# Windowed and neighbourhood attention, routed expert layers, retention, and a binary network

A Trainium2 kernel in raw Bass, and a series of changes to it. Each change is traced through the code, then its result is given.

The kernel keeps 16384 tokens in the residual buffer `h` and runs one instruction stream per engine, ordered against the other engines only by semaphores; `times` raises a negative integer count to zero and adds one to the count it is given. A first phase walks 32 tiles of 512 tokens through `pairs`: the tensor engine projects queries and keys, shifts keys, forms the products for the maxima, scores, values and the output projection. In this phase the vector engine applies the rotary terms, takes maxima, normalizes and writes the projected result plus its bias into rows, while the scalar engine copies keys and values out of PSUM and takes exponentials. Tile buffers such as `rot`, `k_tok` and `v_tok` alternate by parity, and the banks `T`, `J1`, `OT` and `AV` are shared in time between producers and readers. Later phases walk strips of 256 tokens through the neighbourhood attention and then, in a staggered pipeline, through the expert layers, the retention and the binary network.

## The inputs

The reference program's inputs, by name, type and shape:

~~~text
x: float32 [4, 64, 64, 64]
L0_tok_qkv_w: float32 [192, 64]
L0_tok_qkv_b: float32 [192]
L0_tok_proj_w: float32 [64, 64]
L0_tok_proj_b: float32 [64]
L0_attn_W_qkv: float32 [192, 64]
L0_attn_W_proj: float32 [64, 64]
L0_attn_b_proj: float32 [64]
L0_attn_temperature: float32 [1]
L0_ffn_route_id: int32 [64]
L0_ffn_Wi: float32 [128, 64]
L0_ffn_bi: float32 [128]
L0_ffn_Wr: float32 [2, 16, 128, 128]
L0_ffn_br: float32 [2, 16, 128]
L0_ffn_Ws: float32 [2, 1, 128, 128]
L0_ffn_bs: float32 [2, 1, 128]
L0_ffn_Wo: float32 [64, 128]
L0_ffn_bo: float32 [64]
L1_attn_Wqkv: float32 [64, 192]
L1_attn_bqkv: float32 [192]
L1_ffn_weight: float32 [1, 8, 64, 64]
L1_ffn_proj_w: float32 [8, 64]
L1_ffn_proj_b: float32 [8]
L1_ffn_scale: float32 [1, 1, 64]
~~~

## The kernel

This version passes the check below. Parts that the changes do not touch are left out, as marked.

~~~python
from contextlib import ExitStack
import numpy as np
import concourse.bass as bass
from concourse import mybir
F32 = mybir.dt.float32
BF16 = mybir.dt.bfloat16
I32 = mybir.dt.int32
ALU = mybir.AluOpType
ACT = mybir.ActivationFunctionType
AX = mybir.AxisListType
P = 128
B, H, W, C = 4, 64, 64, 64
NH, HD = 8, 8
TOK = B * H * W
TILES = TOK // P
WIN = 8
QP = 4
NQ = QP * QP
HALF = 3
KS = QP + 2 * HALF
NKL = KS * KS
NKT = WIN * WIN
NC = W // QP
GUARD = 16
EDGES = GUARD + HALF * W
FLAT = B * H * W + 2 * EDGES
LEAD = 5
EDGE = (C - 1, 0)
HOT = (0, 1)
BIG = 1.0e9
TINY = 2.0 ** -126
HID, NEXP, NLAY = 128, 16, 2
NG = 8
EPS = 1e-5
ALPHA = 0.99
STRIPS = H // QP
def head_rows():
    r = np.arange(P)
    return r // 32, r % 32 // HD, r % HD
def key_order():
    order = []
    for first, n in ((3, QP), (7, 3), (0, 3)):
        order += [r * KS + first + k for r in range(KS) for k in range(n)]
    return order
def shape_tables():
# ... lines 46 to 80 left out
    t["edge"] = np.tile(edge.reshape(STRIPS, 2, 8, NKL)[:, :, :, order].reshape(STRIPS, 2, 8 * NKL), (B, 1, 1))
# ... lines 82 to 91 left out
    t["decay_q"] = np.tile((ALPHA ** (i + 1) / np.sqrt(C))[None, :], (P, 2)).astype(np.float32)
# ... lines 93 to 104 left out
def build(nc, a, out):
    ctx = ExitStack()
    with ctx:
        def sb(name, shape, dt=F32):
            return ctx.enter_context(nc.sbuf_tensor(name, shape, dt))
        def sem(name):
            return ctx.enter_context(nc.semaphore(name))
        bank = {n: ctx.enter_context(nc.psum_tensor("ps_" + n, [P, 512], F32)) for n in ("T", "J1", "AV", "OT")}
        double = [ctx.enter_context(nc.psum_tensor("ps_D%d" % n, [P, 1024], F32)) for n in range(2)]
# ... lines 114 to 168 left out
        PARTS = 96
# ... lines 170 to 172 left out
        k_d = nc.dram_tensor("k_d", (C, FLAT), F32, kind="Internal").ap()
        v_d = nc.dram_tensor("v_d", (FLAT, C), F32, kind="Internal").ap()
        q_d = nc.dram_tensor("q_d", (NSTRIP, P, P), F32, kind="Internal").ap()
# ... lines 176 to 188 left out
        def named(prefix, *names):
            return {n: sem(prefix + "_" + n) for n in names}
        def times(count, most=None):
            if isinstance(count, int):
                return max(min(count, most) if most else count, 0) + 1
            return count + 1
        s_settled = sem("settled")
        def settle(eng):
            eng.sem_inc(s_settled, 1)
# ... lines 198 to 201 left out
        L = named("pre", "stats", "mv", "veps", "rstd", "xn", "xT_ps", "xT_sb", "kq_ps", "v_ps", "k_sb", "q_sb", "v_sb", "stored0", "stored1",
                  "padded", "biased")
        FF = named("ffn", "stats", "mv", "veps", "rstd", "xn", "xT_ps", "xT_sb", "w_in", "hid_ps", "hid_sb", "biased", "out_ps", "h_done")
        RT = named("ret", "stats", "mv", "veps", "rstd", "xn", "xT_ps", "xT_sb", "uv_ps", "ud", "v", "kd", "s_ps", "sd", "state", "out_ps", "h_done")
        BN = named("bin", "stats", "mv", "veps", "rstd", "xn", "xs", "g_ps", "gates", "x_ps", "xg", "x_in", "w_ps", "sign", "clip",
                   "y_part", "ysum", "y_ps", "ys", "y", "stored")
        CREDIT = 4
        def credited(count):
            return count + 1 + CREDIT
# ... lines 211 to 213 left out
        def top_half(ap):
            return ap.bitcast(BF16).rearrange("p (n e) -> p n e", e=2)[:, :, 1]
        s_loc, m_loc = [bank["S0"], bank["S1"]], [bank["J2"], bank["MX"]]
        def rows_of(x):
            return slice(C * x, C * (x + 1))
        def window(ab, p):
            w = 4 * ab + p
            return slice(w * NKT, (w + 1) * NKT)
        def inside(i):
            return i if not isinstance(i, int) or 0 <= i < NSTRIP else None
        def staggered(eng, strips):
            for j in range(8):
                strips(j, j % 2)
            with eng.Fori(8, NSTRIP - 2, 2) as j:
                strips(j, 0)
                strips(j + 1, 1)
            for j in range(NSTRIP - 2, NSTRIP + 7):
                strips(j, j % 2)
        def ring(n, par):
            return double[(n + par) % 2]
        def unit(k, par):
            return ring(k - 1 if k < 6 else k, par)
# ... lines 236 to 246 left out
        def ahead(j, par):
            i = j * 2 + par
            m = i + LEAD
            return m if not isinstance(i, int) or m < NSTRIP else None
        def made(j, par):
            i = j * 2 + par
            return min(i + LEAD + 1, NSTRIP) if isinstance(i, int) else i + LEAD + 1
        def pairs(eng, part, end=1):
            part(0, 0)
            part(0, 1)
            with eng.Fori(1, NT // 2 - end) as j:
                part(j, 0)
                part(j, 1)
            for j in range(NT // 2 - end, NT // 2):
                part(j, 0)
                part(j, 1)
        def after(j, par):
            return (j, 1) if par == 0 else (j + 1, 0)
        def before(j, par):
            return (j, 0) if par == 1 else (j - 1, 1)
        NT = TOK // 512
        NS = TOK // 256
        def value_rows(i, group):
            first, n = ((0, QP), (1, 3), (NC - 1, 3))[group]
            src = v_d[bass.ds(i * (QP * W) + GUARD + first, NC), :]
            return bass.AP(src.tensor, src.offset, [[W * C, KS], [NC * C, n], [1, NC * C]])
        def value_keys(par, group):
            at, n = ((0, QP), (QP * KS, 3), (7 * KS, 3))[group]
            return v_patch[at:at + KS * n, par, :, :].rearrange("k a c -> k (a c)")
# ... lines 276 to 291 left out
            def x_in(i, par):
                sp.wait_ge(T1["v_ps"], times(i - 1))
                sp.dma_start(xT[:, par, :], a["x"][bass.ds(i, 1), :, :].rearrange("a r n -> (a r) n")).then_inc(T1["x_in%d" % par], 16)
# ... lines 295 to 322 left out
            def stored(pair, par):
                sp.wait_ge(L["stored%d" % par], times((pair + 1) * 48))
# ... lines 325 to 332 left out
            def edge_in(i, par):
                sp.wait_ge(T2["scores"], credited((i - 1) * 2))
                settle(sp)
                sp.dma_start(key_rows[EDGE[0]:C + EDGE[1] + 1, par, :], a["edge"][bass.ds(i, 1), :, :].rearrange("a x n -> (a x) n")).then_inc(T2["edge_in%d" % par], 16)
            def front():
                store_rows(0, 0)
                store_rows(1, 1)
                sp.wait_ge(L["padded"], times(16 * 4))
                stored(0, 0)
                stored(0, 1)
                keys_in(0)
                store_rows(2, 0)
# ... lines 345 to 357 left out
            def weights_in(i):
                sp.wait_ge(FF["hid_sb"], times(i * 3))
                settle(sp)
                e = sp.value_load(route_x[0:1, bass.ds(i, 1)], min_val=0, max_val=NEXP)
                sp.dma_start(w_exp[:, :, :], experts[:, :, bass.ds(e, 1), :].rearrange("p l a n -> p l (a n)")).then_inc(FF["w_in"], 16)
            def store(i):
                sp.wait_ge(BN["y"], times(i + 1))
                settle(sp)
                sp.dma_start(o_v[:, bass.ds(i * 2, 2), :], yo[:, :, :]).then_inc(BN["stored"], 16)
            def spread_in(g, par):
                sp.wait_ge(BN["xg"], times(g + 1))
                sp.wait_ge(BN["w_ps"], times((g - 1) * 8))
                for part in range(3):
                    for n in range(4):
                        sp.dma_start(x_parts[par][32 * part:32 * (part + 1), 1024 * n:1024 * (n + 1)], xg[32 * n:32 * (n + 1), :]).then_inc(BN["x_in"], 16)
# ... lines 373 to 385 left out
        def _(gp):
# ... lines 387 to 410 left out
            def patches(buf):
                v = buf[:, :]
                near = bass.AP(v.tensor, v.offset + 8, [list(v.ap[0]), [1, 8], [NC, QP * KS]])
                far = bass.AP(v.tensor, v.offset + 9, [list(v.ap[0]), [1, 8], [NC - 2, 2], [W, KS], [NC, 3]])
                return near, far
            def inv_std(name, q, i):
                _, _, veps, rstd = ln_sb[name]
                gp.wait_ge(q["veps"], times(i + 1))
                gp.tensor_tensor(rstd[:, :], veps[:, :], minus_half[:, 0:veps.shape[1]], ALU.pow).then_inc(q["rstd"], 1)
            def norm_and_bias(m):
                inv_std("pre", L, m)
                bias_rows(m)
            def bias_rows(m):
                gp.wait_ge(L["xn"], times((m + 1) * 2))
                settle(gp)
                gp.tensor_tensor(h[:, bass.ds(m * 2, 2), :], h[:, bass.ds(m * 2, 2), :],
                                 bias2[:, :].rearrange("p (a c) -> p a c", a=1).broadcast_to((P, 2, C)), ALU.add).then_inc(L["biased"], 1)
            def strip_patches(i, par):
                gp.wait_ge(T2["q_in"], times((i + 1) * 16))
                gp.wait_ge(T2["scores"], credited((i - 1) * 2))
                settle(gp)
                gp.tensor_tensor(q_block[:, par, :].rearrange("c (p h q) -> c p h q", h=NH, q=NQ),
                                 q_st[:, :].rearrange("c (p a q) -> c p a q", a=1, q=NQ).broadcast_to((P, 8, NH, NQ)),
                                 q_mask[:, :].rearrange("c (a h e) -> c a h e", a=1, e=1).broadcast_to((P, 8, NH, NQ)),
                                 ALU.mult).then_inc(T2["q_block"], 1)
                gp.wait_ge(T2["k_in"], times((i + 1) * 32))
                settle(gp)
# ... lines 438 to 441 left out
            def front():
                for m in range(LEAD + 1):
                    norm_and_bias(m)
                gp.wait_ge(T1["scores"], times(NT))
                strip_patches(0, 0)
                strip_patches(1, 1)
# ... lines 448 to 477 left out
        def _(pe):
# ... lines 479 to 487 left out
            def tok_qk(i, pair, par):
                pe.wait_ge(T1["x_in%d" % par], times((pair + 1) * 16))
                pe.wait_ge(T1["rope_mul"], times(i * 2))
                pe.wait_ge(T1["k_sb"], times(i * 2))
                settle(pe)
                pe.matmul(bank["T"][:, :], w_qk[0:C, :], xT[0:C, par, :], start=True, stop=True)
                pe.matmul(bank["J1"][:, :], w_qk[C:P, :], xT[C:P, par, :], start=True, stop=True).then_inc(T1["qk_ps"], 1)
            def tok_keys(i, par):
                pe.wait_ge(T1["rope"], times(i + 1))
                settle(pe)
                pe.matmul(bank["J1"][:, :], key_shift[:, :], rot[:, par, :], start=True, stop=True).then_inc(T1["k_ps"], 1)
            def tok_v(i, par):
                pe.wait_ge(T1["v_sb"], times(i * 4))
                pe.wait_ge(T1["h_done"], times(i - 2))
                settle(pe)
                for p in range(4):
                    for ab in range(2):
                        for e in range(2):
                            at = 256 + (p * 2 + ab) * 32
                            mm = pe.matmul(bank["OT"][rows_of(e), at:at + 32], xT[rows_of(e), par, window(ab, p)], w_v1[rows_of(e), 32 * e:32 * (e + 1)],
                                           start=True, stop=True)
                mm.then_inc(T1["v_ps"], 1)
            def tok_max(i, par, g):
                pe.wait_ge(T1["k_sb"], times((i + 1) * 2))
                pe.wait_ge(T1["exp_done"], times((i - 1) * 4 + 2 * g + 2))
                settle(pe)
                for p in range(4):
                    for ab in range(2):
                        for j in (2 * g, 2 * g + 1):
                            r = slice(32 * j, 32 * (j + 1))
                            mm = pe.matmul(s_tok[j][C * ab:C * (ab + 1), p * P:(p + 1) * P],
                                           top_half(rot[r, par, window(ab, p)]),
                                           top_half(k_tok[par][r, 4 * ab + p, :]),
                                           start=True, stop=True)
                mm.then_inc(T1["max_ps"], 1)
            def tok_top(i):
                pe.wait_ge(T1["max_done"], times((i + 1) * 4))
                settle(pe)
                pe.transpose(s_tok[3][:, 0:P], top1[:, :, :].rearrange("q j n -> q (j n)"), ident[:, :]).then_inc(T1["top_ps"], 1)
            def tok_scores(i, par):
                pe.wait_ge(T1["top_sb"], times(i + 1))
                settle(pe)
                for p in range(4):
# ... lines 531 to 533 left out
                    for ab in range(2):
                        at = slice((p * 2 + ab) * NKT, (p * 2 + ab + 1) * NKT)
                        for j in range(4):
                            r = slice(32 * j, 32 * (j + 1))
                            mm = pe.matmul(s_tok[j][:, at], k_tok[par][r, 4 * ab + p, :], rot[r, par, window(ab, p)], start=False, stop=ab == 1)
                mm.then_inc(T1["scores"], 1)
            def tok_values(i, par):
                pe.wait_ge(T1["exp_done"], times(i * 4 + 4))
                pe.wait_ge(T1["v_sb"], times((i + 1) * 4))
                pe.wait_ge(T1["attn_out"], times(i))
                settle(pe)
                for ab in range(2):
                    for j in range(4):
                        pe.matmul(bank["AV"][32 * j:32 * (j + 1), 256:512], ones_32[:, ab, :],
                                  prob1[:, j, :].rearrange("k (p s q) -> k s p q", p=4, s=2)[:, ab, :, :], start=ab == 0, stop=ab == 1)
                for p in range(4):
                    for ab in range(2):
                        for j in range(4):
                            at = slice((p * 2 + ab) * NKT, (p * 2 + ab + 1) * NKT)
                            mm = pe.matmul(bank["AV"][32 * j:32 * (j + 1), p * NKT:(p + 1) * NKT], v_tok[par][:, p, ab, j, :], prob1[:, j, at],
                                           start=ab == 0, stop=ab == 1)
                mm.then_inc(T1["av_done"], 1)
            def tok_project(i):
                pe.wait_ge(T1["attn_out"], times(i + 1))
                pe.wait_ge(T1["v_sb"], times((min(i + 3, NT) if isinstance(i, int) else i + 3) * 4))
                pe.wait_ge(T1["h_done"], times(i))
                settle(pe)
                for y in range(4):
                    for y2 in range(2):
                        for ab in range(2):
                            at = 32 * (2 * y2 + ab)
                            mm = pe.matmul(bank["OT"][at:at + 32, y * C:(y + 1) * C], aT1[:, 32 * (2 * y + y2):32 * (2 * y + y2 + 1)],
                                           w_p1_rows[:, ab, :], start=True, stop=True)
                mm.then_inc(T1["proj"], 1)
            def tok(j, par):
                i = j * 2 + par
                last = isinstance(i, int)
                more = not last or i + 1 < NT
                tok_top(i)
                if more:
                    tok_v(i + 1, 1 - par)
                tok_scores(i, par)
                if more:
                    tok_keys(i + 1, 1 - par)
                if not last or i:
                    tok_project(i - 1)
                if more:
                    tok_max(i + 1, 1 - par, 0)
                if not last or i + 2 < NT:
                    tok_qk(i + 2, j + 1, par)
                if more:
                    tok_max(i + 1, 1 - par, 1)
                tok_values(i, par)
            tok_qk(0, 0, 0)
            tok_keys(0, 0)
            tok_v(0, 0)
            tok_max(0, 0, 0)
            tok_max(0, 0, 1)
            tok_qk(1, 0, 1)
            pairs(pe, tok)
            tok_project(NT - 1)
            pe.wait_ge(s_later, 16 * NLATER)
            pe.wait_ge(s_const, NCONST)
            def pre_turn(m):
                pe.wait_ge(L["xn"], times((m + 1) * 2))
                pe.wait_ge(L["xT_sb"], times(m))
                settle(pe)
                for t in range(2):
                    mm = pe.transpose(bank["T"][0:C, 256 + t * P:256 + (t + 1) * P], xn[:, t, :], ident[:, :])
                mm.then_inc(L["xT_ps"], 1)
            def pre_values(m, par):
                pe.wait_ge(L["xT_sb"], times(m + 1))
                pe.wait_ge(L["v_sb"], times(m))
                settle(pe)
                for t in range(2):
                    mm = pe.matmul(bank["OT"][:, 256 + t * C:256 + (t + 1) * C], xnp[:, par, :].rearrange("c (n t) -> c t n", t=2)[:, t, :], w_v2[:, :], start=True, stop=True)
                mm.then_inc(L["v_ps"], 1)
            def pre_keys(m, par, added):
                pe.wait_ge(L["k_sb"], times(m))
                pe.wait_ge(L["q_sb"], times(m))
                pe.wait_ge(T2["h_done"], times(added))
                settle(pe)
                pe.matmul(bank["J1"][:, 256:512], w_kq2[:, :], xnp[:, par, :], start=True, stop=True).then_inc(L["kq_ps"], 1)
            def peak(j, par, g):
                i = j * 2 + par
# ... lines 619 to 633 left out
            def turn_maxima(i, turned):
                pe.wait_ge(L["xT_sb"], times(turned))
                pe.wait_ge(T2["max_done"], times((i + 1) * 4))
                pe.wait_ge(T2["negmax"], times(i))
                pe.transpose(bank["T"][:, 0:P], m_sb[:, :], ident[:, :]).then_inc(T2["maxT"], 1)
            def scores(j, par, g):
                i = j * 2 + par
                if g == 0:
# ... lines 642 to 644 left out
                for u in range(4):
# ... lines 646 to 649 left out
                    for x in range(2):
                        at = 4 * g + u
                        mm = pe.matmul(s_loc[x][0:NKL, u * P:(u + 1) * P], key_patch[rows_of(x), par, at * NKL:(at + 1) * NKL],
                                       q_block[rows_of(x), par, at * P:(at + 1) * P], start=False, stop=True)
                mm.then_inc(T2["scores"], 1)
            def values(j, par, g):
                i = j * 2 + par
                if g == 0:
                    pe.wait_ge(T2["v_in%d" % par], times((j + 1) * 48))
                    pe.wait_ge(T2["attn_out"], times(i))
                    pe.wait_ge(L["v_sb"], times(made(j, par)))
                pe.wait_ge(T2["exp_done"], times(i * 4 + 2 * g + 2))
                settle(pe)
# ... lines 663 to 677 left out
            def project(i, taken):
                pe.wait_ge(L["k_sb"], times(taken))
                pe.wait_ge(L["q_sb"], times(taken))
                pe.wait_ge(T2["attn_out"], times(i + 1))
# ... lines 682 to 724 left out
            def strips(j, par):
# ... lines 726 to 735 left out
                def signed(q, k):
                    if k == 1:
                        pe.wait_ge(BN["clip"], times(q + 1))
                    else:
                        pe.wait_ge(BN["sign"], times(q * 7 + (k if k else 1)))
# ... lines 741 to 777 left out
                if f is not None or g is not None:
# ... lines 779 to 784 left out
                    if f is not None:
                        pe.matmul(bank["J1"][:, 0:256], w_i[0:C, :], xfgT[0:C, :], start=True, stop=True).then_inc(FF["hid_ps"], 1)
                    if g is not None:
                        pe.matmul(bank["T"][:, 0:256], w_gate[C:P, :], xfgT[C:P, :], start=True, stop=True).then_inc(BN["g_ps"], 1)
# ... lines 789 to 798 left out
                if f is not None:
                    pe.wait_ge(FF["w_in"], times((f + 1) * 16))
                    pe.wait_ge(FF["hid_sb"], times(f * 3 + 1))
                    settle(pe)
                    pe.matmul(bank["J1"][:, 0:256], w_exp[:, 0, 0:HID], hidT[:, 0, :], start=True, stop=True).then_inc(FF["hid_ps"], 1)
                if q is not None:
                    signed(q, 2)
# ... lines 806 to 829 left out
                if f is not None:
                    pe.wait_ge(FF["hid_sb"], times(f * 3 + 2))
                    settle(pe)
                    pe.matmul(bank["J1"][:, 0:256], w_exp[:, 1, 0:HID], hidT[:, 1, :], start=True, stop=True).then_inc(FF["hid_ps"], 1)
                if g is not None:
                    if q is not None:
# ... lines 836 to 869 left out
                    pe.wait_ge(RT["state"], times((r + 1) * 2))
                    settle(pe)
                    for t in range(2):
                        pe.matmul(bank["OT"][:, 256 + t * C:256 + (t + 1) * C], sd3[:, t, :], v3[:, t, :], start=True, stop=False)
                        mm = pe.matmul(bank["OT"][:, 256 + t * C:256 + (t + 1) * C], ud3[:, t * P:(t + 1) * P], state[:, 2 * par + t, :], start=False, stop=True)
                    mm.then_inc(RT["out_ps"], 1)
                if n is not None:
                    if isinstance(n, int) and n == 0:
                        pe.wait_ge(s_placed, 13)
                        pe.wait_ge(s_clear, 2)
                    pe.wait_ge(BN["x_in"], times((n + 1) * 192))
                if q is not None:
                    signed(q, 6)
                if n is not None:
                    weights(0, 1 - par, ring(8, par))
            staggered(pe, strips)
        @block.scalar
        def _(act):
            act.wait_ge(s_w, 16 * NFIRST)
            act.wait_ge(s_const, NFIRST_CONST)
            act.activation(rstd_warm[:, :], ident[:, 0:1], ACT.Exp)
            def tok_keys(i, par):
                act.wait_ge(T1["k_ps"], times(i + 1))
                for e in range(2):
                    act.activation(k_tok[par][:, :, NKT * e:NKT * (e + 1)], bank["J1"][:, :].rearrange("r (w k) -> r w k", w=WIN), ACT.Copy, scale=head_row[:, e:e + 1]).then_inc(T1["k_sb"], 1)
            def tok_v(i, par):
                act.wait_ge(T1["v_ps"], times(i + 1))
                act.wait_ge(T1["av_done"], times(i - 1))
                for ab in range(2):
                    for e in range(2):
                        at = HD * (2 * e + ab)
                        act.activation(v_tok[par][rows_of(e), :, ab, :, at:at + HD],
                                       bank["OT"][rows_of(e), 256:512].rearrange("k (p s h d) -> k p s h d", p=4, s=2, d=HD)[:, :, ab, :, :], ACT.Copy).then_inc(T1["v_sb"], 1)
            def tok(j, par):
                i = j * 2 + par
                last = isinstance(i, int)
                act.wait_ge(T1["top_ps"], times(i + 1))
                act.activation(top1_T[:, :], s_tok[3][:, 0:P], ACT.Copy, scale=-1.0).then_inc(T1["top_sb"], 1)
                more = not last or i + 1 < NT
                if more:
                    tok_v(i + 1, 1 - par)
                act.wait_ge(T1["av_done"], times(i))
                act.wait_ge(T1["scores"], times(i + 1))
                for n in range(4):
                    if n == 2 and more:
                        tok_keys(i + 1, 1 - par)
                    act.activation(prob1[:, n, :], s_tok[n][:, :], ACT.Exp).then_inc(T1["exp_done"], 1)
            tok_keys(0, 0)
            tok_v(0, 0)
            pairs(act, tok)
            act.wait_ge(s_later, 16 * NLATER)
            act.wait_ge(s_const, NCONST)
            def pre_turned(m, par):
                act.wait_ge(L["xT_ps"], times(m + 1))
                act.wait_ge(L["kq_ps"], times(m - 1))
                act.activation(xnp[0:C, par, :].rearrange("c (r b q) -> c r b q", r=QP, b=QP),
                               bank["T"][0:C, 256:512].rearrange("c (r q b) -> c r b q", r=QP, b=QP), ACT.Copy).then_inc(L["xT_sb"], 1)
            def pre_values(m, pair, par):
                act.wait_ge(L["v_ps"], times(m + 1))
                act.wait_ge(L["stored%d" % par], times(pair * 48))
                act.activation(v_sb[:, par, :, :], bank["OT"][:, 256:384].rearrange("p (t c) -> p t c", t=2), ACT.Copy).then_inc(L["v_sb"], 1)
            def pre_keys(m, pair, par):
                act.wait_ge(L["kq_ps"], times(m + 1))
                act.wait_ge(L["stored%d" % par], times(pair * 48))
                act.activation(kpad[:, par, :], bank["J1"][0:C, 256:512], ACT.Copy).then_inc(L["k_sb"], 1)
            def neg_max(i, par):
                act.wait_ge(T2["maxT"], times(i + 1))
                act.activation(mT[:, par, :], bank["T"][:, 0:P], ACT.Copy, scale=-1.0).then_inc(T2["negmax"], 1)
            def front():
                for m in range(LEAD):
# ... lines 940 to 942 left out
                neg_max(0, 0)
                act.wait_ge(T1["av_done"], times(NT))
                act.wait_ge(L["padded"], times(16 * 4))
                for par in range(2):
# ... lines 947 to 949 left out
            def values_in(i, par, group):
                act.wait_ge(T2["av_done"], credited((i - 1) * 2))
                settle(act)
                act.dma_start(value_keys(par, group), value_rows(i, group)).then_inc(T2["v_in%d" % par], 16)
            def strip(j, par):
# ... lines 955 to 957 left out
                def weights(g):
                    act.wait_ge(T2["scores"], credited(i * 2 + g + 1))
                    act.wait_ge(T2["av_done"], credited((i - 1) * 2 + g + 1))
                    for x in range(2):
                        act.activation(prob1[0:NKL, 2 * g + x, :], s_loc[x][0:NKL, :], ACT.Exp).then_inc(T2["exp_done"], 1)
# ... lines 963 to 980 left out
            def strips(j, par):
                f, r, g, q, p = (inside(j - k) for k in (1, 2, 4, 6, 7))
                def sign(k):
                    act.wait_ge(BN["w_ps"], times(q * 8 + k + 1))
                    act.wait_ge(BN["y_part"], times(q * 4 + k // 2 - 1))
                    act.activation(sgn[:, k % 4, :], unit(k, par)[:, :], ACT.Sign).then_inc(BN["sign"], 1)
                if q is not None:
                    sign(0)
                if p is not None:
                    act.wait_ge(BN["y_part"], times(p * 4 + 4))
                    act.wait_ge(BN["y_ps"], times(p))
                    act.activation(ysum[:, :], bank["AV"][:, 0:256], ACT.Copy).then_inc(BN["ysum"], 1)
                if f is not None or g is not None:
                    act.wait_ge(FF["xT_ps"], times(j))
                    act.activation(xfgT[:, :], bank["T"][:, 0:256], ACT.Copy).then_inc(FF["xT_sb"], 1)
                if g is not None:
                    act.wait_ge(BN["x_ps"], times(g))
# ... lines 998 to 1000 left out
                if f is not None:
                    act.wait_ge(FF["hid_ps"], times(f * 3 + 1))
                    act.activation(hidT[:, 0, :], bank["J1"][:, 0:256], ACT.Relu, bias=b_i[:, 0:1]).then_inc(FF["hid_sb"], 1)
                if r is not None:
                    act.wait_ge(RT["xT_ps"], times(r + 1))
                    act.activation(xrT[:, :], bank["OT"][:, 0:256], ACT.Copy).then_inc(RT["xT_sb"], 1)
                if q is not None:
                    sign(3)
                if f is not None:
                    act.wait_ge(FF["hid_ps"], times(f * 3 + 2))
                    act.activation(hidT[:, 1, :], bank["J1"][:, 0:256], ACT.Relu, bias=w_exp[:, 0, HID:HID + 1]).then_inc(FF["hid_sb"], 1)
                if q is not None:
                    sign(4)
                if r is not None:
                    act.wait_ge(RT["ud"], times(r + 1))
                    act.activation(v3[:, :, :], bank["OT"][:, 256:384].rearrange("p (t c) -> p t c", t=2), ACT.Copy).then_inc(RT["v"], 1)
                if q is not None:
                    sign(5)
                if f is not None:
                    act.wait_ge(FF["hid_ps"], times(f * 3 + 3))
                    act.activation(hidT[:, 2, :], bank["J1"][:, 0:256], ACT.Relu, bias=w_exp[:, 1, HID:HID + 1]).then_inc(FF["hid_sb"], 1)
                if q is not None:
                    for k in range(6, 8):
# ... lines 1024 to 1026 left out
        def _(dve):
# ... lines 1028 to 1038 left out
            def normalize(name, q, i, src, dst, turned, count):
# ... lines 1040 to 1042 left out
                for t in range(mv.shape[1]):
                    s = src(t)
                    d = dst(t)
                    if len(d.shape) == 3:
                        s = s.rearrange("p (a c) -> p a c", a=1).broadcast_to((P, 2, C))
                    dve.tensor_scalar(d, s, mv[:, t, 0:1], rstd[:, t:t + 1], ALU.subtract, ALU.mult).then_inc(q["xn"], 1)
            def rows(t0, n):
                return h[:, bass.ds(t0, n), :]
            def row(t0):
                return lambda t: h[:, bass.ds(t0 + t, 1), :].rearrange("p a c -> p (a c)")
# ... lines 1053 to 1055 left out
            dve.tensor_copy(bias1[:, :], bank["AV"][:, 0:C]).then_inc(s_bias, 1)
            dve.wait_ge(s_bias, 2)
            def routes():
                dve.wait_ge(s_later, 16 * NLATER)
                dve.wait_ge(s_const, NCONST)
                dve.tensor_copy(route_f[:, :], route_i[:, :]).then_inc(s_parts, 1)
                dve.tensor_scalar(route_ok[:, :], route_i[:, :], 0.0, None, ALU.is_ge).then_inc(s_route, 1)
                dve.wait_ge(s_route, 1)
                dve.scalar_tensor_tensor(out=route_ok[:, :], in0=route_i[:, :], scalar=float(NEXP), in1=route_ok[:, :], op0=ALU.is_lt, op1=ALU.mult).then_inc(s_route, 1)
                dve.wait_ge(s_route, 2)
                dve.scalar_tensor_tensor(out=route_f[:, :], in0=route_i[:, :], scalar=-float(NEXP), in1=route_ok[:, :], op0=ALU.add, op1=ALU.mult).then_inc(s_parts, 1)
                dve.wait_ge(s_parts, 2)
                dve.tensor_scalar(route_x[:, :], route_f[:, :], float(NEXP), None, ALU.add).then_inc(s_route, 1)
            def tok_rope(i, par):
                dve.wait_ge(T1["qk_ps"], times(i + 1))
                dve.wait_ge(T1["rope"], times(i))
                dve.scalar_tensor_tensor(out=t_cos[:, :], in0=bank["T"][:, :], scalar=b_qk[:, 0:1], in1=cos[:, :], op0=ALU.add, op1=ALU.mult).then_inc(T1["rope_mul"], 1)
                dve.scalar_tensor_tensor(out=t_sin[:, :], in0=bank["J1"][:, :], scalar=b_qk[:, 1:2], in1=sin[:, :], op0=ALU.add, op1=ALU.mult).then_inc(T1["rope_mul"], 1)
                dve.wait_ge(T1["rope_mul"], times((i + 1) * 2))
                dve.wait_ge(T1["scores"], times(i - 1))
                dve.tensor_tensor(rot[:, par, :], t_cos[:, :], t_sin[:, :], ALU.add).then_inc(T1["rope"], 1)
            def tok_rows(i):
                dve.wait_ge(T1["proj"], times(i + 1))
                settle(dve)
                dve.tensor_tensor(rows(i * 4, 4), bank["OT"][:, 0:256].rearrange("p (t c) -> p t c", t=4),
                                  bias1[:, :].rearrange("p (a c) -> p a c", a=1).broadcast_to((P, 4, C)), ALU.add).then_inc(T1["h_done"], 1)
            def tok_normalize(i):
                dve.wait_ge(T1["av_done"], times(i + 1))
                dve.reciprocal(rec1[:, :], bank["AV"][:, 256:512]).then_inc(T1["rec_done"], 1)
                dve.wait_ge(T1["rec_done"], times(i + 1))
                dve.wait_ge(T1["proj"], times(i))
                dve.tensor_tensor(aT1[:, 0:256].rearrange("r (y p x) -> r p y x", y=WIN, p=4),
                                  bank["AV"][:, 0:256].rearrange("r (p y x) -> r p y x", p=4, y=WIN),
                                  rec1[:, :].rearrange("r (p y x) -> r p y x", p=4, y=WIN), ALU.mult).then_inc(T1["attn_out"], 1)
            def tok_max(i):
                dve.wait_ge(T1["top_ps"], times(i))
                for j in range(4):
                    dve.wait_ge(T1["max_ps"], times(i * 2 + j // 2 + 1))
                    dve.tensor_reduce(top1[:, j, 0:NH], s_tok[j][:, :].rearrange("q (w k) -> q w k", k=NKT), AX.X, ALU.max).then_inc(T1["max_done"], 1)
            def tok(j, par):
                i = j * 2 + par
                last = isinstance(i, int)
                if not last or i:
                    tok_normalize(i - 1)
                    tok_rows(i - 1)
                if not last or i + 1 < NT:
                    tok_max(i + 1)
                if not last or i + 2 < NT:
                    tok_rope(i + 2, par)
            tok_rope(0, 0)
            tok_max(0)
            tok_rope(1, 1)
            pairs(dve, tok)
            tok_normalize(NT - 1)
            tok_rows(NT - 1)
            routes()
            def pre_norm(m):
                normalize("pre", L, m, row(m * 2), lambda t: xn[:, t, :], L["xT_ps"], m)
            def pre_moments(m):
                moments("pre", L, m, row(m * 2))
            def pre_queries(m, pair, par):
                dve.wait_ge(L["kq_ps"], times(m + 1))
                dve.wait_ge(L["stored%d" % par], times(pair * 48))
                dve.tensor_scalar(q_sb[C:P, par, :].rearrange("c (p r w) -> c p r w", p=16, r=QP),
                                  bank["J1"][C:P, 256:512].rearrange("c (r w p) -> c p r w", p=16, r=QP),
                                  temp[C:P, :], float(HD ** -0.5), ALU.mult, ALU.mult).then_inc(L["q_sb"], 1)
            def maxima(i, g):
                dve.wait_ge(T2["max_ps"], times(i * 2 + g + 1))
                dve.wait_ge(T2["maxT"], times(i))
                for x in range(2):
                    dve.tensor_reduce(m_sb[:, C * x + HOT[x] + 4 * g:C * x + HOT[x] + 4 * g + 4], m_loc[x][:, 0:4 * NKL].rearrange("p (u n) -> p u n", u=4),
                                      AX.X, ALU.max).then_inc(T2["max_done"], 1)
            def weigh(i):
                dve.wait_ge(T2["av_done"], credited((i + 1) * 2))
                dve.reciprocal(rec2[:, :], bank["OT"][:, 0:P]).then_inc(T2["rec_done"], 1)
                dve.wait_ge(T2["rec_done"], times(i + 1))
                dve.wait_ge(T2["proj"], times(i))
                dve.tensor_tensor(aT1[:, :].rearrange("m (a n) -> m a n", a=4), bank["AV"][:, :].rearrange("m (a n) -> m a n", a=4),
                                  rec2[:, :].rearrange("m (a n) -> m a n", a=1).broadcast_to((P, 4, P)), ALU.mult).then_inc(T2["attn_out"], 1)
            def residual(i):
                dve.wait_ge(L["biased"], times(i + 1))
                dve.wait_ge(T2["proj"], times(i + 1))
                dve.tensor_tensor(rows(i * 2, 2), bank["J1"][:, 0:128].rearrange("p (t c) -> p t c", t=2), rows(i * 2, 2), ALU.add).then_inc(T2["h_done"], 1)
            def front():
                pre_moments(0)
# ... lines 1141 to 1171 left out
            def add_rows(i, ps, q):
                dve.tensor_tensor(rows(i * 2, 2), bank[ps][:, 0:128].rearrange("p (t c) -> p t c", t=2), rows(i * 2, 2), ALU.add).then_inc(q["h_done"], 1)
            def gate_weights(j):
                if j == 0:
                    dve.tensor_copy(spread[:, :], spread_f[:, :]).then_inc(s_placed, 1)
                    dve.tensor_copy(lane_sum[:, 0, :], lane_sum_f[:, :]).then_inc(s_placed, 1)
                    dve.tensor_scalar(lane_sum[:, 1, :], lane_sum_f[:, :], 1.0 / TINY, None, ALU.mult).then_inc(s_placed, 1)
                    dve.tensor_copy(half_sum[:, :], half_sum_f[:, :]).then_inc(s_qk, 1)
                    dve.wait_ge(s_qk, 2)
# ... lines 1181 to 1195 left out
                if j in (3, 4):
                    for lane in (2 * j - 6, 2 * j - 5):
                        dve.tensor_scalar(w_parts[0:PARTS, :, :, lane, :], w_sel.rearrange("p (n h o) -> p n h o", n=16, h=2),
                                          lane_mask[0:PARTS, lane:lane + 1], None, ALU.mult).then_inc(s_placed, 1)
            def strips(j, par):
                e, f, r, b, g, q, p = (inside(j - k) for k in (0, 1, 2, 3, 4, 6, 7))
                turns = min(max(j, 0), NSTRIP + 3) if isinstance(j, int) else j
                if q is not None:
                    dve.wait_ge(BN["w_ps"], times(q * 8 + 2))
                    dve.wait_ge(BN["y_part"], times(q * 4 - 1))
                    dve.tensor_scalar(sgn[:, 1, :], unit(1, par)[:, :], -TINY, TINY, ALU.max, ALU.min).then_inc(BN["clip"], 1)
                if r is not None:
                    normalize("ret", RT, r, row(r * 2), lambda t: xn_r[:, t, 0:C], RT["xT_ps"], r)
                    dve.wait_ge(RT["s_ps"], times(r))
                    dve.wait_ge(RT["xn"], times((r + 1) * 2))
                    dve.tensor_scalar(kd3[:, 0, 0:C + 1], xn_r[:, 0, 0:C + 1], decay_k[:, :], None, ALU.mult).then_inc(RT["kd"], 1)
                    dve.tensor_scalar(kd3[:, 1, 0:C + 1], xn_r[:, 1, 0:C + 1], decay_k[:, :], keep[:, 0, bass.ds(r, 1)], ALU.mult, ALU.mult).then_inc(RT["kd"], 1)
                if b is not None:
                    dve.wait_ge(RT["out_ps"], times(b + 1))
# ... lines 1215 to 1225 left out
                if r is not None:
                    dve.wait_ge(RT["uv_ps"], times(r + 1))
                    dve.tensor_tensor(ud3[:, :], bank["OT"][:, 0:256], decay_q[:, :], ALU.mult).then_inc(RT["ud"], 1)
                if p is not None:
                    dve.wait_ge(BN["y_ps"], times(p + 1))
                    dve.wait_ge(BN["y"], times(p))
                    dve.tensor_tensor(ys[:, :, :], bank["T"][:, 256:256 + 2 * C].rearrange("p (t c) -> p t c", t=2),
                                      scale_bc[:, :].rearrange("p (a c) -> p a c", a=1).broadcast_to((P, 2, C)), ALU.mult).then_inc(BN["ys"], 1)
                if e is not None:
                    normalize("ffn", FF, e, row(e * 2), lambda t: xn_fg[:, t, 0:C], FF["xT_ps"], turns)
                if b is not None:
                    normalize("bin", BN, b, row(b * 2), lambda t: xn_fg[:, t, C:P], FF["xT_ps"], turns)
                if g is not None:
# ... lines 1239 to 1241 left out
                    dve.tensor_tensor(xg[:, :].rearrange("r (n t) -> r n t", n=4), ring(5, par)[:, :].rearrange("r (n t) -> r n t", n=4),
                                      gates[:, :].rearrange("r (a t) -> r a t", a=1).broadcast_to((P, 4, 256)), ALU.mult).then_inc(BN["xg"], 1)
                if p is not None:
                    dve.wait_ge(BN["ys"], times(p + 1))
                    dve.wait_ge(BN["stored"], times(p * 16))
                    dve.tensor_tensor(yo[:, :, :], ys[:, :, :], rows(p * 2, 2), ALU.add).then_inc(BN["y"], 1)
                if r is not None:
                    dve.wait_ge(RT["s_ps"], times(r + 1))
                    dve.wait_ge(RT["state"], times(r * 2))
                    dve.scalar_tensor_tensor(out=state[:, 2 * par + 1, :], in0=state[:, 2 * par, :], scalar=float(ALPHA ** P),
                                             in1=bank["OT"][:, 384:384 + C], op0=ALU.mult, op1=ALU.add).then_inc(RT["state"], 1)
                    dve.tensor_tensor(sd3[:, :, :], bank["OT"][:, 0:256].rearrange("p (t n) -> p t n", t=2),
                                      decay[:, :].rearrange("p (a n) -> p a n", a=1).broadcast_to((P, 2, P)), ALU.mult).then_inc(RT["sd"], 1)
# ... lines 1255 to 1269 left out
NFIRST, NLATER, NFIRST_CONST = 12, 32, 7
NSTRIP = TOK // 256
NCONST = 18
def _with_bias(w, b):
    return np.concatenate([w, b[None, :]], 0)
def kernel(x, L0_tok_qkv_w, L0_tok_qkv_b, L0_tok_proj_w, L0_tok_proj_b, L0_attn_W_qkv, L0_attn_W_proj, L0_attn_b_proj,
# ... lines 1276 to 1281 left out
    arr["x"] = np.tile(n(x).reshape(TOK // 512, WIN, W // WIN, WIN, C).transpose(0, 4, 2, 1, 3).reshape(TOK // 512, C, WIN * W), (1, 2, 1))
# ... lines 1283 to 1287 left out
    arr["w_v1"] = np.tile(w[2 * C:].T, (2, 1))
# ... lines 1289 to 1297 left out
    arr["w_p2"] = np.tile(np.where(part, n(L0_attn_W_proj).T[:, None, :], np.float32(0.0)), (2, 1, 1))
# ... lines 1299 to 1309 left out
    arr["w_gate"] = np.pad(np.tile(n(L1_ffn_proj_w).T, (1, P // NG)), ((C, 0), (0, 0)))
    arr["b_gate"] = np.tile(n(L1_ffn_proj_b), P // NG).reshape(P, 1)
    arr["w_bin"] = np.tile(n(L1_ffn_weight)[0].reshape(NG, 4, 4, 4, C).transpose(3, 0, 2, 1, 4).reshape(32, -1), (3, 1))
# ... lines 1313 to 1317 left out
    for k, v in arr.items():
        v = np.ascontiguousarray(v)
        arrays["in_" + k] = v
        aps[k] = nc.dram_tensor("in_" + k, v.shape, mybir.dt.from_np(v.dtype), kind="ExternalInput").ap()
    o = nc.dram_tensor("out_0", (B, H * W, C), F32, kind="ExternalOutput").ap()
# ... lines 1323 to 1325 left out
~~~

## The check

Each version is built for the chip and then run in the instruction-level simulator with its race detector on. The run must end, and the outputs must be finite and agree with the reference within bounds. A version can fail by a data race (a PSUM bank conflict among them), a semaphore race, a deadlock, NaN or inf, wrong values, a read of memory that it has not written, or a refusal by the build. The simulator fills memory that was never written with NaN and refuses most reads of bytes that still belong to an earlier tile.

## Change 1, to the kernel above

~~~diff
--- before.py
+++ after.py
@@ -888,10 +888,6 @@
             act.wait_ge(s_w, 16 * NFIRST)
             act.wait_ge(s_const, NFIRST_CONST)
             act.activation(rstd_warm[:, :], ident[:, 0:1], ACT.Exp)
-            def tok_keys(i, par):
-                act.wait_ge(T1["k_ps"], times(i + 1))
-                for e in range(2):
-                    act.activation(k_tok[par][:, :, NKT * e:NKT * (e + 1)], bank["J1"][:, :].rearrange("r (w k) -> r w k", w=WIN), ACT.Copy, scale=head_row[:, e:e + 1]).then_inc(T1["k_sb"], 1)
             def tok_v(i, par):
                 act.wait_ge(T1["v_ps"], times(i + 1))
                 act.wait_ge(T1["av_done"], times(i - 1))
@@ -911,10 +907,7 @@
                 act.wait_ge(T1["av_done"], times(i))
                 act.wait_ge(T1["scores"], times(i + 1))
                 for n in range(4):
-                    if n == 2 and more:
-                        tok_keys(i + 1, 1 - par)
                     act.activation(prob1[:, n, :], s_tok[n][:, :], ACT.Exp).then_inc(T1["exp_done"], 1)
-            tok_keys(0, 0)
             tok_v(0, 0)
             pairs(act, tok)
             act.wait_ge(s_later, 16 * NLATER)
@@ -1074,6 +1067,12 @@
                 dve.wait_ge(T1["rope_mul"], times((i + 1) * 2))
                 dve.wait_ge(T1["scores"], times(i - 1))
                 dve.tensor_tensor(rot[:, par, :], t_cos[:, :], t_sin[:, :], ALU.add).then_inc(T1["rope"], 1)
+            def tok_keys(i, par):
+                dve.wait_ge(T1["k_ps"], times(i + 1))
+                dve.wait_ge(T1["scores"], times(i - 1))
+                for e in range(2):
+                    dve.tensor_scalar(k_tok[par][:, :, NKT * e:NKT * (e + 1)], bank["J1"][:, :].rearrange("r (w k) -> r w k", w=WIN),
+                                      head_row[:, e:e + 1], None, ALU.mult).then_inc(T1["k_sb"], 1)
             def tok_rows(i):
                 dve.wait_ge(T1["proj"], times(i + 1))
                 settle(dve)
@@ -1097,12 +1096,16 @@
                 last = isinstance(i, int)
                 if not last or i:
                     tok_normalize(i - 1)
+                if not last or i + 1 < NT:
+                    tok_keys(i + 1, 1 - par)
+                if not last or i:
                     tok_rows(i - 1)
                 if not last or i + 1 < NT:
                     tok_max(i + 1)
                 if not last or i + 2 < NT:
                     tok_rope(i + 2, par)
             tok_rope(0, 0)
+            tok_keys(0, 0)
             tok_max(0)
             tok_rope(1, 1)
             pairs(dve, tok)
~~~

The change moves `tok_keys`, which scales `bank["J1"]` into `k_tok`, from the scalar engine to the vector engine, with an added wait on `T1["scores"]`. Two things are to be checked: whether each `T1["k_ps"]` wait in the vector engine's order is met by matmuls needing nothing that engine issues later, and whether `times(i - 1)` on `T1["scores"]` covers the last reads of `k_tok[par]` before its overwrite.

In the vector engine's `tok` for tile `i`, `tok_keys(i + 1, 1 - par)` follows `tok_normalize(i - 1)` and waits for the `T1["k_ps"]` of tile `i + 1`. The tensor engine issues that matmul behind `tok_top(i)`, `tok_v(i + 1, 1 - par)` and `tok_scores(i, par)`. From the vector engine these four need `max_done` of tile `i`, `h_done` of tile `i - 2` and `rope` of tile `i + 1`, all issued in the turn for `i - 1` or before the loop. `tok_project(i - 1)` and both `tok_max` groups stand behind that matmul. Before the loop, `tok_keys(0, 0)` needs from the vector engine only the copy into `bias1` and `tok_rope(0, 0)`, both issued earlier. No `k_ps` wait closes a circle.

`k_tok[par]` alternates by parity, so tile `i` overwrites the keys of tile `i - 2`. Their readers are `tok_max` and then `tok_scores`, whose last matmul gives one `T1["scores"]` per tile. `times(i - 1)` asks for `i - 1` increments, tiles 0 to `i - 2`. The Trainium skill's TensorE page states that matmuls complete in program order, so that increment covers every earlier read.

Verdict: it passes the check.

Result: the version passed the check.

## Change 2, to the kernel above

~~~diff
--- before.py
+++ after.py
@@ -555,7 +555,7 @@
                 mm.then_inc(T1["av_done"], 1)
             def tok_project(i):
                 pe.wait_ge(T1["attn_out"], times(i + 1))
-                pe.wait_ge(T1["v_sb"], times((min(i + 3, NT) if isinstance(i, int) else i + 3) * 4))
+                pe.wait_ge(T1["v_sb"], times((min(i + 2, NT) if isinstance(i, int) else i + 2) * 4))
                 pe.wait_ge(T1["h_done"], times(i))
                 settle(pe)
                 for y in range(4):
~~~

The change lowers by one tile, four increments, the count of `T1["v_sb"]` that `tok_project` awaits before its matmuls into `bank["OT"]`. Two things are to be checked: whether the remaining waits keep `tok_project`'s writes to `bank["OT"]` ordered against the scalar engine's `tok_v` reads of that bank, and whether `tok_v` on the tensor engine still rewrites columns 256 to 511 only after they are copied out.

`tok_project(i - 1)` runs in the tensor engine's turn for tile `i`, behind `tok_v(i + 1, 1 - par)`. It writes columns 0 to 255 of `bank["OT"]` on all partitions. The scalar engine's `tok_v(i + 1, 1 - par)` reads columns 256 to 511 of that bank in four activations, each adding one to `T1["v_sb"]`. The lowered wait asks for `(i + 1) * 4` increments, tiles 0 to `i`, which `tok_v(i + 1, 1 - par)` on the tensor engine had already awaited. `T1["top_sb"]` marks a copy that the scalar engine issues before those four; `attn_out` and `h_done` come from the vector engine and depend on older tiles. In turn 1, `tok_project(0)` needs eight increments while the copies of tile 2 may be running.

`tok_v(i, par)` on the tensor engine still waits for `times(i * 4)`, all copies of tiles 0 to `i - 1`, so columns 256 to 511 are not rewritten early.

The Trainium skill's PSUM page counts two engines on one bank and quadrant as a collision even at disjoint columns, so the first projection matmul races the scalar engine's read.

Verdict: it fails with a data race.

Result: the version failed with a data race.

~~~text
PsumBankConflict: PSUM bank conflict (core 0): PE WRITE(ps_OT) and the earlier Activation READ(ps_OT) both use PSUM bank 3, partitions 0-31, and nothing orders them: the earlier instruction is Activation instruction #22 and engine PE is only synchronized with Activation instructions through #19. Two engines may not access one 2048-byte PSUM bank within the same 32-partition quadrant at the same time, reads included and whether or not their bytes overlap (here partitions 0-63 on Activation and 0-31 on PE): the bank is one single-ported RAM per partition and the hardware does not arbitrate. On trn2 the NEFF runs to completion and NRT reports TRAINIUM_NC_ERROR_TYPE_PSUM_COLLISION (NRT_EXEC_COMPLETED_WITH_ERR, code 1004), a colliding read can return corrupted data and a colliding Activation or DVE write is mostly dropped; measured for every pairing of a PE write, an Activation read or write and a DVE read or write in one block, clean across quadrants and across banks. Order the two with a semaphore wait, or put them on different banks. (neuron-cc's scheduler fences such pairs, in a pass concourse does not run; Tile serializes the accesses to each PSUM bank.)
[cut]
~~~

## Change 3, on top of change 1

~~~diff
--- before.py
+++ after.py
@@ -579,10 +579,9 @@
                     tok_project(i - 1)
                 if more:
                     tok_max(i + 1, 1 - par, 0)
+                    tok_max(i + 1, 1 - par, 1)
                 if not last or i + 2 < NT:
                     tok_qk(i + 2, j + 1, par)
-                if more:
-                    tok_max(i + 1, 1 - par, 1)
                 tok_values(i, par)
             tok_qk(0, 0, 0)
             tok_keys(0, 0)
~~~

In the tensor engine's `tok`, the change issues both `tok_max` groups for the next tile back to back and places `tok_qk` for the tile after it behind them. Two things are to be checked: whether the `T1["exp_done"]` count awaited by the second `tok_max` is reachable without the later `tok_qk`, and whether the vector engine reaches `tok_max` without first needing the `T1["qk_ps"]` increment of that `tok_qk`.

In the turn for tile `i`, the second group `tok_max(i + 1, 1 - par, 1)` waits for `T1["exp_done"]` at `times(i * 4 + 4)`, the four exponentials of each tile through `i`. The scalar engine issues them after `av_done` at `times(i)` and `scores` at `times(i + 1)`, given by `tok_values(i - 1)` and `tok_scores(i, par)`, both ahead on the tensor engine. In the version it starts from, nothing stands between the four. The group's `k_sb` wait is met by the vector engine's `tok_keys(i + 1, 1 - par)`, which needs a `k_ps` matmul also ahead. No wait of this group reaches `tok_qk(i + 2, j + 1, par)`.

The vector engine's turn is `tok_normalize(i - 1)`, `tok_keys(i + 1, 1 - par)`, `tok_rows(i - 1)`, `tok_max(i + 1)`, `tok_rope(i + 2, par)`. Only the last awaits the `qk_ps` of tile `i + 2`; the preceding `qk_ps` wait concerned tile `i + 1`, issued a turn earlier. `tok_rows(i - 1)` needs `tok_project(i - 1)`, ahead of both groups. `tok_qk` keeps its `rope_mul` and `k_sb` waits for tile `i + 1`, so `T` and `J1` are overwritten only after they are read.

Verdict: it passes the check.

Result: the version passed the check.
